# A change to a kernel

A Trainium2 kernel in Tile. Each change is traced through the code before it is run; then its result is given, and at the end why.

## The inputs

From the reference program:

~~~python
kernel_name = 'mk_decoder_preln_d2_seqx_r4_165c09'
~~~

The reference program's inputs, by name, type and shape:

~~~text
x: float32 [16, 128, 256]
ctx_1024: float32 [16, 128, 256]
itok_Bx1xSx1_0_63: int32 [16, 1, 128, 1]
mask_BxSxS2_bf0: bool [16, 128, 128]
L0_attn_qk: float32 [256, 256]
L0_attn_ov: float32 [256, 256]
L0_xattn_Wq: float32 [256, 256]
L0_xattn_bq: float32 [256]
L0_xattn_Wk: float32 [256, 256]
L0_xattn_bk: float32 [256]
L0_xattn_Wv: float32 [256, 256]
L0_xattn_bv: float32 [256]
L0_ffn_w_router: float32 [256, 16]
L0_ffn_b_router: float32 [16]
L0_ffn_w1: float32 [1024, 256]
L0_ffn_b1: float32 [1024]
L0_ffn_w2: float32 [256, 1024]
L0_ffn_b2: float32 [256]
L1_attn_w_qkv: float32 [768, 256]
L1_attn_b_qkv: float32 [768]
L1_attn_w_o: float32 [256, 256]
L1_attn_b_o: float32 [256]
L1_xattn_ln_q_w: float32 [256]
L1_xattn_ln_q_b: float32 [256]
L1_xattn_w_q: float32 [256, 256]
L1_xattn_b_q: float32 [256]
L1_xattn_ln_k_w: float32 [256]
L1_xattn_ln_k_b: float32 [256]
L1_xattn_w_k: float32 [256, 256]
L1_xattn_b_k: float32 [256]
L1_xattn_ln_v_w: float32 [256]
L1_xattn_ln_v_b: float32 [256]
L1_xattn_w_v: float32 [256, 256]
L1_xattn_b_v: float32 [256]
L1_xattn_ln_o_w: float32 [256]
L1_xattn_ln_o_b: float32 [256]
L1_xattn_w_o: float32 [256, 256]
L1_xattn_b_o: float32 [256]
L1_ffn_gate_weight: float32 [8, 256]
L1_ffn_w_gate: float32 [8, 128, 256]
L1_ffn_w_up: float32 [8, 128, 256]
L1_ffn_w_down: float32 [8, 256, 128]
L1_ffn_ws_gate: float32 [256, 256]
L1_ffn_ws_up: float32 [256, 256]
L1_ffn_ws_down: float32 [256, 256]
~~~

## The kernel

This version passes the check below.

~~~python
from contextlib import ExitStack
import numpy as np
import concourse.bass as bass
import concourse.tile as tile
from concourse import mybir
from concourse._compat import with_exitstack
F32 = mybir.dt.float32
I32 = mybir.dt.int32
U8 = mybir.dt.uint8
AF = mybir.ActivationFunctionType
ALU = mybir.AluOpType
AX = mybir.AxisListType
B, S, D = 16, 128, 256
P = 128
DC = D // P
G = 4
NG = B // G
GT = G * S
H, HD = 16, 16
HC = P // HD
HA = HD + 1
NB, TOPB = 16, 4
BPC = P // 64
NE, TOPE = 8, 2
FLT_MAX = float(np.finfo(np.float32).max)
NEG_FILL = -10000000.0
EPS = 1e-05
C_IDENT, C_ROT, C_COSK, C_SINK, C_COSQ, C_SINQ, C_CAUSAL = (i * P for i in range(7))
C_HEADS = 7 * P
C_TRI16 = C_HEADS + HC
C_TRI8 = C_TRI16 + NB * NB
C_ALL = C_TRI8 + NE * NE
COLS = [
    ("L0_xattn_bq", 2), ("L0_xattn_bk", 2), ("L0_ffn_b1", 8), ("L1_attn_b_q", 2), ("L1_attn_b_k", 2),
    ("L1_xattn_ln_q_w", 2), ("L1_xattn_ln_q_b", 2), ("L1_xattn_ln_k_w", 2), ("L1_xattn_ln_k_b", 2),
    ("L1_xattn_ln_v_w", 2), ("L1_xattn_ln_v_b", 2), ("L1_xattn_ln_o_w", 2), ("L1_xattn_ln_o_b", 2),
    ("L1_xattn_b_q", 2), ("L1_xattn_b_k", 2),
]
ROWS = [
    ("L0_xattn_bv", D), ("L0_ffn_b2", D), ("L1_attn_b_v", D), ("L1_attn_b_o", D),
    ("L1_xattn_b_v", D), ("L1_xattn_b_o", D), ("L0_ffn_b_router", NB),
]
def _places(items):
    at, out = 0, {}
    for name, n in items:
        out[name] = (at, at + n)
        at += n
    return out, at
COL_AT, N_COLS = _places(COLS)
ROW_AT, N_ROWS = _places(ROWS)
@with_exitstack
def decoder(ctx: ExitStack, tc: tile.TileContext, a: dict, out: bass.AP):
    nc = tc.nc
    PSUM = bass.MemoryType.PSUM
    keep = ctx.enter_context(tc.tile_pool(name="keep", bufs=1))
    wts = ctx.enter_context(tc.tile_pool(name="wts", bufs=1))
    work = ctx.enter_context(tc.tile_pool(name="work", bufs=2))
    small = ctx.enter_context(tc.tile_pool(name="small", bufs=4))
    ps_big = ctx.enter_context(tc.tile_pool(name="ps_big", bufs=2, space=PSUM))
    ps_mid = ctx.enter_context(tc.tile_pool(name="ps_mid", bufs=2, space=PSUM))
    ps_out = ctx.enter_context(tc.tile_pool(name="ps_out", bufs=2, space=PSUM))
    consts = keep.tile([P, C_ALL], F32, name="consts")
    nc.sync.dma_start(consts, a["consts"])
    x = [keep.tile([P, G, D], F32, name=f"x{g}") for g in range(NG)]
    c = [keep.tile([P, G, D], F32, name=f"c{g}") for g in range(NG)]
    cols = keep.tile([P, N_COLS], F32, name="cols")
    rows = keep.tile([P, N_ROWS], F32, name="rows")
    mask = keep.tile([P, B, S], U8, name="mask")
    cell_q = keep.tile([P, B], I32, name="cell_q")
    def load(name, n_chunks, width, tag, bufs=None):
        t = wts.tile([P, n_chunks, width], F32, tag=tag, name=name, bufs=bufs)
        nc.sync.dma_start(t, a[name])
        return t
    def load_seqs(dst, src, g):
        nc.sync.dma_start(dst[g], src[g * G : (g + 1) * G].rearrange("b s d -> s b d"))
    load_seqs(x, a["x"], 0)
    qk = load("qk", DC, D, "wa", 8)
    ov = load("ov", DC, D, "wa", 8)
    for g in range(1, NG):
        load_seqs(x, a["x"], g)
    nc.sync.dma_start(cols, a["cols"])
    nc.sync.dma_start(rows, a["rows"].partition_broadcast(P))
    nc.sync.dma_start(mask, a["mask"])
    for g in range(NG):
        load_seqs(c, a["ctx"], g)
    nc.sync.dma_start(cell_q, a["cell_q"])
    ident = consts[:, C_IDENT : C_IDENT + P]
    rot = consts[:, C_ROT : C_ROT + P]
    causal = consts[:, C_CAUSAL : C_CAUSAL + P]
    heads = consts[:, C_HEADS : C_HEADS + HC]
    def col(name, i):
        at = COL_AT[name][0] + i
        return cols[:, at : at + 1]
    def row(name):
        return rows[:, slice(*ROW_AT[name])]
    fill = keep.tile([P, 1], F32, name="fill")
    nc.vector.memset(fill, NEG_FILL)
    power = keep.tile([P, G], F32, name="power")
    nc.vector.memset(power, -0.5)
    def over_heads(t):
        return t.unsqueeze(1).to_broadcast([P, HC, t.shape[-1]])
    def along(t, n):
        return t.unsqueeze(2).to_broadcast([t.shape[0], t.shape[1], n])
    def normalise(src):
        mv = small.tile([P, G, 2], F32, tag="mv", name="mv")
        for j in range(G):
            st = small.tile([P, 6], F32, tag="st", name="st")
            nc.vector.bn_stats(st, src[:, j, :])
            nc.vector.bn_aggr(mv[:, j, :], st)
        rstd = small.tile([P, G], F32, tag="rstd", name="rstd")
        nc.gpsimd.tensor_scalar(rstd, mv[:, :, 1], EPS, None, ALU.add)
        nc.gpsimd.tensor_tensor(rstd, rstd, power, ALU.pow)
        xn = work.tile([P, G, D], F32, tag="xn", name="xn", bufs=3)
        for j in range(G):
            nc.vector.tensor_scalar(
                xn[:, j, :], src[:, j, :], mv[:, j, 0:1], rstd[:, j : j + 1], ALU.subtract, ALU.mult
            )
        return xn
    def transposed_psum(src):
        t = ps_big.tile([P, DC, GT], F32, tag="big", name="tps")
        for d in range(DC):
            for j in range(G):
                nc.tensor.transpose(t[:, d, j * S : (j + 1) * S], src[:, j, d * P : (d + 1) * P], ident)
        return t
    def transposed(src, tag="xnT"):
        t = transposed_psum(src)
        sb = work.tile([P, DC, GT], F32, tag=tag, name="srcT")
        nc.scalar.copy(sb, t)
        return sb
    def project_T(w, at, xT, evacuate):
        for e in range(DC):
            ps = ps_mid.tile([P, GT], F32, tag="mid", name="pj")
            for d in range(DC):
                nc.tensor.matmul(
                    ps, w[:, d, at + e * P : at + (e + 1) * P], xT[:, d, :], start=d == 0, stop=d == DC - 1
                )
            evacuate(e, ps)
    def project(w, at, xT, j):
        ps = ps_out.tile([P, D], F32, tag="out", name="pr")
        for d in range(DC):
            nc.tensor.matmul(
                ps, xT[:, d, j * S : (j + 1) * S], w[:, d, at : at + D], start=d == 0, stop=d == DC - 1
            )
        return ps
    def queries(w, at, xT, bias, scale):
        qT = work.tile([P, DC, GT], F32, tag="qkT", name="qT", bufs=3)
        project_T(
            w, at, xT,
            lambda e, ps: nc.vector.tensor_scalar(qT[:, e, :], ps, col(bias, e), scale, ALU.add, ALU.mult),
        )
        return qT
    def keys(w, at, xT, bias):
        kT = work.tile([P, DC, GT], F32, tag="qkT", name="kT", bufs=3)
        project_T(
            w, at, xT,
            lambda e, ps: nc.scalar.activation(kT[:, e, :], ps, AF.Identity, bias=col(bias, e)),
        )
        return kT
    def values(w, at, xT, bias):
        v = work.tile([P, G, H, HA], F32, tag="v", name="v")
        nc.gpsimd.memset(v[:, :, :, HD:HA], 1.0)
        for j in range(G):
            ps = project(w, at, xT, j)
            nc.vector.tensor_tensor(
                v[:, j, :, 0:HD],
                ps.rearrange("p (h e) -> p h e", e=HD),
                row(bias).rearrange("p (h e) -> p h e", e=HD),
                ALU.add,
            )
        return v
    def attention(qT, kT, v, j, masked=None, cap=None):
        o = ps_out.tile([P, H, HA], F32, tag="out", name="o")
        for e in range(DC):
            kb = work.tile([P, HC, S], F32, tag="kb", name="kb", bufs=5)
            nc.gpsimd.tensor_tensor(
                kb, over_heads(kT[:, e, j * S : (j + 1) * S]), along(heads, S), ALU.mult
            )
            s = ps_big.tile([P, HC, S], F32, tag="big", name="s")
            for n in range(2):
                nc.tensor.matmul(
                    s[:, 4 * n : 4 * n + 4, :], qT[:, e, j * S : (j + 1) * S], kb[:, 4 * n : 4 * n + 4, :],
                    start=True, stop=True,
                )
            p = work.tile([P, HC, S], F32, tag="p", name="p", bufs=3)
            if masked is not None:
                nc.vector.copy_predicated(
                    s, over_heads(masked), fill.unsqueeze(2).to_broadcast([P, HC, S])
                )
            if cap is not None:
                nc.vector.tensor_tensor(p, s, over_heads(cap), ALU.min)
                s = p
            m = small.tile([P, HC], F32, tag="m", name="m")
            nc.vector.tensor_reduce(m, s, AX.X, ALU.max)
            nc.vector.tensor_tensor(p, s, along(m, S), ALU.subtract)
            nc.scalar.activation(p, p, AF.Exp)
            pT = work.tile([P, HC, S], F32, tag="pT", name="pT")
            for n in range(2):
                t = ps_mid.tile([P, 4, S], F32, tag="mid", name="pt")
                for h in range(4):
                    nc.tensor.transpose(t[:, h, :], p[:, 4 * n + h, :], ident)
                nc.scalar.copy(pT[:, 4 * n : 4 * n + 4, :], t)
            for h in range(HC):
                nc.tensor.matmul(
                    o[:, e * HC + h, :], pT[:, h, :], v[:, j, e * HC + h, :], start=True, stop=True
                )
        r = small.tile([P, H], F32, tag="r", name="r")
        nc.vector.reciprocal(r, o[:, :, HD])
        on = work.tile([P, H, HD], F32, tag="on", name="on", bufs=3)
        nc.vector.tensor_tensor(on, o[:, :, 0:HD], along(r, HD), ALU.mult)
        return on
    def top_k(scores, n, k, tri_at):
        tri = consts[:, tri_at : tri_at + n * n].rearrange("p (e f) -> p e f", f=n)
        shape = [P, G, n, n]
        other = scores.unsqueeze(2).to_broadcast(shape)
        own = scores.unsqueeze(3).to_broadcast(shape)
        gt = work.tile(shape, F32, tag="p", name="gt", bufs=3)
        eq = work.tile(shape, F32, tag="p", name="eq", bufs=3)
        nc.vector.tensor_tensor(gt, other, own, ALU.is_gt)
        nc.vector.tensor_tensor(eq, other, own, ALU.is_equal)
        nc.gpsimd.tensor_tensor(eq, eq, tri.unsqueeze(1).to_broadcast(shape), ALU.mult)
        nc.gpsimd.tensor_tensor(gt, gt, eq, ALU.add)
        rank = small.tile([P, G, n], F32, tag=f"rank{n}", name="rank")
        nc.vector.tensor_reduce(rank, gt, AX.X, ALU.add)
        sel = small.tile([P, G, n], F32, tag=f"sel{n}", name="sel")
        nc.vector.tensor_scalar(sel, rank, float(k), None, ALU.is_lt)
        return sel
    def per_token_T(t, n):
        ps = ps_mid.tile([n, GT], F32, tag="mid", name="ptt")
        for j in range(G):
            nc.tensor.matmul(ps[:, j * S : (j + 1) * S], t[:, j, :], ident, start=True, stop=True)
        sb = small.tile([n, GT], F32, tag="ptT", name="ptT", bufs=2)
        nc.scalar.copy(sb, ps)
        return sb
    def router(w, xT, n):
        ps = ps_out.tile([P, G, n], F32, tag="out", name="rt")
        for j in range(G):
            for d in range(DC):
                nc.tensor.matmul(
                    ps[:, j, :], xT[:, d, j * S : (j + 1) * S], w[:, d, :], start=d == 0, stop=d == DC - 1
                )
        return ps
    w_q0 = load("L0_q", DC, D, "wa", 8)
    w_k0 = load("L0_k", DC, D, "wa", 8)
    w_v0 = load("L0_v", DC, D, "wa", 8)
    for g in range(NG):
        xn = normalise(x[g])
        xT = transposed(xn)
        qT = work.tile([P, DC, GT], F32, tag="qkT", name="qT0", bufs=3)
        project_T(qk, 0, xT, lambda e, ps: nc.scalar.mul(qT[:, e, :], ps, 0.0625))
        for j in range(G):
            js = slice(j * S, (j + 1) * S)
            v = work.tile([P, D], F32, tag="v1", name="v1")
            nc.scalar.copy(v, project(ov, 0, xT, j))
            s = ps_mid.tile([P, S], F32, tag="mid", name="s0")
            for d in range(DC):
                nc.tensor.matmul(s, qT[:, d, js], xT[:, d, js], start=d == 0, stop=d == DC - 1)
            p = work.tile([P, S], F32, tag="p0", name="p0")
            nc.vector.tensor_tensor(p, s, causal, ALU.min)
            m = small.tile([P, 1], F32, tag="m0", name="m0")
            nc.vector.tensor_reduce(m, p, AX.X, ALU.max, negate=True)
            total = small.tile([P, 1], F32, tag="total", name="total")
            nc.scalar.activation(p, p, AF.Exp, bias=m, accum_out=total)
            t = ps_mid.tile([P, S], F32, tag="mid", name="pt0")
            nc.tensor.transpose(t, p, ident)
            pT = work.tile([P, S], F32, tag="pT0", name="pT0")
            nc.scalar.copy(pT, t)
            o = ps_out.tile([P, D], F32, tag="out", name="o0")
            nc.tensor.matmul(o, pT, v, start=True, stop=True)
            r = small.tile([P, 1], F32, tag="r0", name="r0")
            nc.vector.reciprocal(r, total)
            nc.vector.scalar_tensor_tensor(x[g][:, j, :], o, r, x[g][:, j, :], ALU.mult, ALU.add)
    w1 = load("L0_w1", DC, 4 * D, "f1")
    w2 = load("L0_w2", 8, D, "f2")
    w_r0 = load("L0_router", DC, NB, "r0")
    for g in range(NG):
        cT = transposed(c[g], tag="cT")
        kT = keys(w_k0, 0, cT, "L0_xattn_bk")
        v = values(w_v0, 0, cT, "L0_xattn_bv")
        xT = transposed(normalise(x[g]))
        qT = queries(w_q0, 0, xT, "L0_xattn_bq", 0.25)
        for j in range(G):
            on = attention(qT, kT, v, j, masked=mask[:, g * G + j, :])
            nc.gpsimd.tensor_tensor(
                x[g][:, j, :], x[g][:, j, :], on.rearrange("p h e -> p (h e)"), ALU.add
            )
    w_qkv = load("L1_qkv", DC, 3 * D, "w3")
    blocks = wts.tile([NB, NB, P // BPC], F32, tag="f3", name="blocks")
    nc.vector.tensor_copy(blocks, along(ident[0:NB, 0:NB], P // BPC))
    w_o1 = load("L1_o", DC, D, "wa", 8)
    for g in range(NG):
        xT = transposed(normalise(x[g]))
        rt = router(w_r0, xT, NB)
        pr = small.tile([P, G, NB], F32, tag="pr", name="pr")
        nc.vector.tensor_tensor(
            pr, rt, row("L0_ffn_b_router").unsqueeze(1).to_broadcast([P, G, NB]), ALU.add
        )
        m = small.tile([P, G], F32, tag="mr", name="mr")
        nc.vector.tensor_reduce(m, pr, AX.X, ALU.max)
        nc.vector.tensor_tensor(pr, pr, along(m, NB), ALU.subtract)
        nc.scalar.activation(pr, pr, AF.Exp)
        nc.vector.tensor_reduce(m, pr, AX.X, ALU.add)
        nc.vector.reciprocal(m, m)
        nc.vector.tensor_tensor(pr, pr, along(m, NB), ALU.mult)
        selT = per_token_T(top_k(pr, NB, TOPB, C_TRI16), NB)
        for j in range(G):
            nc.gpsimd.tensor_tensor(x[g][:, j, :], x[g][:, j, :], row("L0_ffn_b2"), ALU.add)
        hm = []
        for f in range(8):
            if f % 2 == 0:
                hm.append(work.tile([P, 2, GT], F32, tag="kb", name="hm", bufs=5))
            hp = ps_big.tile([P, 2, GT], F32, tag="big", name="hp")
            for d in range(DC):
                nc.tensor.matmul(
                    hp[:, 0, :], w1[:, d, f * P : (f + 1) * P], xT[:, d, :], start=d == 0, stop=d == DC - 1
                )
            nc.tensor.matmul(
                hp[:, 1, :],
                blocks[:, f * BPC : (f + 1) * BPC, :].rearrange("k e r -> k (e r)"),
                selT, start=True, stop=True,
            )
            hr = work.tile([P, GT], F32, tag="tmp", name="hr", bufs=3)
            nc.scalar.activation(hr, hp[:, 0, :], AF.Relu, bias=col("L0_ffn_b1", f))
            nc.vector.tensor_tensor(hm[-1][:, f % 2, :], hp[:, 1, :], hr, ALU.mult)
        for j in range(G):
            y = ps_out.tile([P, D], F32, tag="out", name="y0")
            for f in range(8):
                nc.tensor.matmul(
                    y, hm[f // 2][:, f % 2, j * S : (j + 1) * S], w2[:, f, :], start=f == 0, stop=f == 7
                )
            nc.vector.tensor_tensor(x[g][:, j, :], x[g][:, j, :], y, ALU.add)
    w_q2 = load("L1_xq", DC, D, "wa", 8)
    w_k2 = load("L1_xk", DC, D, "wa", 8)
    w_v2 = load("L1_xv", DC, D, "wa", 8)
    w_o2 = load("L1_xo", DC, D, "wa", 8)
    w_gate = load("L1_gate", DC, NE * P, "f1")
    w_up = load("L1_up", DC, NE * P, "f2")
    w_down = load("L1_down", NE, D, "f3")
    w_r1 = load("L1_router", DC, NE, "r1")
    def output_projection(on, w, g, j, gain=None, bias=None):
        t = ps_mid.tile([P, DC, S], F32, tag="mid", name="ot")
        for d in range(DC):
            nc.tensor.transpose(t[:, d, :], on[:, d * P : (d + 1) * P], ident)
        oT = work.tile([P, DC, S], F32, tag="oT", name="oT")
        if gain is None:
            nc.scalar.copy(oT, t)
        else:
            for d in range(DC):
                nc.scalar.activation(
                    oT[:, d, :], t[:, d, :], AF.Identity, bias=col(bias, d), scale=col(gain, d)
                )
        y = project(w, 0, oT, 0)
        nc.vector.tensor_tensor(x[g][:, j, :], x[g][:, j, :], y, ALU.add)
    for g in range(NG):
        xn = normalise(x[g])
        xT = transposed(xn)
        qT = queries(w_qkv, 0, xT, "L1_attn_b_q", 0.0625)
        kT = keys(w_qkv, D, xT, "L1_attn_b_k")
        v = values(w_qkv, 2 * D, xT, "L1_attn_b_v")
        for j in range(G):
            nc.gpsimd.tensor_tensor(xn[:, j, :], xn[:, j, :], row("L1_attn_b_o"), ALU.add)
            nc.gpsimd.tensor_tensor(x[g][:, j, :], x[g][:, j, :], xn[:, j, :], ALU.add)
        for j in range(G):
            on = attention(qT, kT, v, j)
            output_projection(on.rearrange("p h e -> p (h e)"), w_o1, g, j)
    def rotate(t, cos_at, sin_at):
        over = lambda at: consts[:, at : at + P].unsqueeze(1).to_broadcast([P, G, S])
        for e in range(DC):
            ps = ps_mid.tile([P, G, S], F32, tag="mid", name="rps")
            nc.tensor.matmul(ps, rot, t[:, e, :], start=True, stop=True)
            rs = work.tile([P, G, S], F32, tag="tmp", name="rs", bufs=3)
            nc.vector.tensor_tensor(rs, ps, over(sin_at), ALU.mult)
            te = t[:, e, :].rearrange("p (g s) -> p g s", s=S)
            nc.gpsimd.tensor_tensor(te, te, over(cos_at), ALU.mult)
            nc.gpsimd.tensor_tensor(te, te, rs, ALU.add)
    for g in range(NG):
        ct = transposed_psum(normalise(c[g]))
        kin = work.tile([P, DC, GT], F32, tag="cT", name="kin")
        vin = work.tile([P, DC, GT], F32, tag="cT", name="vin")
        for d in range(DC):
            for dst, n in ((kin, "k"), (vin, "v")):
                nc.scalar.activation(
                    dst[:, d, :], ct[:, d, :], AF.Identity,
                    bias=col(f"L1_xattn_ln_{n}_b", d), scale=col(f"L1_xattn_ln_{n}_w", d),
                )
        kT = keys(w_k2, 0, kin, "L1_xattn_b_k")
        rotate(kT, C_COSK, C_SINK)
        v = values(w_v2, 0, vin, "L1_xattn_b_v")
        qt = transposed_psum(normalise(normalise(x[g])))
        qin = work.tile([P, DC, GT], F32, tag="xnT", name="qin")
        for d in range(DC):
            nc.scalar.activation(
                qin[:, d, :], qt[:, d, :], AF.Identity,
                bias=col("L1_xattn_ln_q_b", d), scale=col("L1_xattn_ln_q_w", d),
            )
        qT = queries(w_q2, 0, qin, "L1_xattn_b_q", 0.25)
        rotate(qT, C_COSQ, C_SINQ)
        cell_k = work.tile([P, GT], I32, tag="cell_k", name="cell_k", bufs=1)
        nc.sync.dma_start(cell_k, a["cell_k"][:, g * GT : (g + 1) * GT].partition_broadcast(P))
        on = work.tile([P, G, D], F32, tag="xn", name="on4", bufs=3)
        for j in range(G):
            b = g * G + j
            cap = work.tile([P, S], F32, tag="cap", name="cap")
            nc.vector.tensor_scalar(
                cap, cell_k[:, j * S : (j + 1) * S], cell_q[:, b : b + 1], -0.5, ALU.is_equal, ALU.add
            )
            nc.vector.scalar_tensor_tensor(cap, cap, FLT_MAX, causal, ALU.mult, ALU.min)
            o = attention(qT, kT, v, j, cap=cap)
            nc.gpsimd.tensor_tensor(x[g][:, j, :], x[g][:, j, :], row("L1_xattn_b_o"), ALU.add)
            nc.gpsimd.tensor_copy(on[:, j, :], o.rearrange("p h e -> p (h e)"))
        onn = normalise(on)
        for j in range(G):
            output_projection(onn[:, j, :], w_o2, g, j, "L1_xattn_ln_o_w", "L1_xattn_ln_o_b")
    w_shared = load("L1_shared", DC, 3 * D, "w3")
    for g in range(NG):
        xT = transposed(normalise(x[g]))
        rt = router(w_r1, xT, NE)
        sc = small.tile([P, G, NE], F32, tag="sc", name="sc")
        nc.scalar.activation(sc, rt, AF.Sigmoid)
        sel = top_k(sc, NE, TOPE, C_TRI8)
        nc.vector.tensor_tensor(sel, sel, sc, ALU.mult)
        den = small.tile([P, G], F32, tag="den", name="den")
        nc.vector.tensor_reduce(den, sel, AX.X, ALU.add)
        nc.vector.tensor_scalar(den, den, 1e-20, None, ALU.add)
        nc.vector.reciprocal(den, den)
        nc.vector.tensor_tensor(sel, sel, along(den, NE), ALU.mult)
        nc.vector.tensor_scalar(sel, sel, 2.5, None, ALU.mult)
        wT = per_token_T(sel, NE)
        hm = []
        for f in range(NE + DC):
            if f % 2 == 0:
                hm.append(work.tile([P, 2, GT], F32, tag="kb", name="hm1", bufs=5))
            if f < NE:
                pair = (w_gate, f * P), (w_up, f * P)
            else:
                pair = (w_shared, (f - NE) * P), (w_shared, D + (f - NE) * P)
            gu = ps_big.tile([P, 2, GT], F32, tag="big", name="gu")
            for n, (w, at) in enumerate(pair):
                for d in range(DC):
                    nc.tensor.matmul(
                        gu[:, n, :], w[:, d, at : at + P], xT[:, d, :], start=d == 0, stop=d == DC - 1
                    )
            h = hm[-1][:, f % 2, :]
            sg = work.tile([P, GT], F32, tag="tmp", name="sg", bufs=3)
            nc.scalar.activation(sg, gu[:, 0, :], AF.Sigmoid)
            nc.vector.tensor_tensor(sg, gu[:, 0, :], sg, ALU.mult)
            nc.vector.tensor_tensor(h, gu[:, 1, :], sg, ALU.mult)
            if f < NE:
                wb = ps_mid.tile([P, GT], F32, tag="mid", name="wb")
                nc.tensor.matmul(wb, ident[0:NE, f : f + 1].to_broadcast([NE, P]), wT, start=True, stop=True)
                nc.vector.tensor_tensor(h, wb, h, ALU.mult)
        for j in range(G):
            y = ps_out.tile([P, D], F32, tag="out", name="y1")
            for f in range(NE + DC):
                down = w_down[:, f, :] if f < NE else w_shared[:, f - NE, 2 * D :]
                nc.tensor.matmul(
                    y, hm[f // 2][:, f % 2, j * S : (j + 1) * S], down, start=f == 0, stop=f == NE + DC - 1
                )
            nc.vector.tensor_tensor(x[g][:, j, :], x[g][:, j, :], y, ALU.add)
        nc.sync.dma_start(out[g * G : (g + 1) * G].rearrange("b s d -> s b d"), x[g])
def _constants():
    t = np.zeros((P, C_ALL), np.float32)
    t[:, C_IDENT : C_IDENT + P] = np.eye(P)
    for i in range(0, P, 2):
        t[i + 1, C_ROT + i] = -1.0
        t[i, C_ROT + i + 1] = 1.0
    inv = (1.0 / np.float32(10000.0) ** (np.arange(0, HD, 2, dtype=np.float32) / np.float32(HD))).astype(np.float32)
    inv = np.tile(np.repeat(inv, 2), HC)[:, None]
    at = np.arange(S, dtype=np.float32)[None, :]
    for cos_at, sin_at, pos in ((C_COSK, C_SINK, at), (C_COSQ, C_SINQ, at - np.float32(64))):
        angle = (pos * inv).astype(np.float32).astype(np.float64)
        t[:, cos_at : cos_at + S] = np.cos(angle)
        t[:, sin_at : sin_at + S] = np.sin(angle)
    t[:, C_CAUSAL : C_CAUSAL + S] = np.where(np.tril(np.ones((S, S), bool)), FLT_MAX, -FLT_MAX)
    t[:, C_HEADS : C_HEADS + HC] = np.arange(P)[:, None] // HD == np.arange(HC)[None, :]
    for n, at in ((NB, C_TRI16), (NE, C_TRI8)):
        t[:, at : at + n * n] = np.tril(np.ones((n, n)), -1).reshape(1, n * n)
    return t
def _layout(i):
    def chunks(w):
        w = np.asarray(w)
        return np.ascontiguousarray(w.reshape(-1, P, w.shape[1]).transpose(1, 0, 2))
    def chunks_T(w):
        return chunks(np.asarray(w).T)
    b_qkv = np.asarray(i["L1_attn_b_qkv"])
    flat = dict(i, L1_attn_b_q=b_qkv[:D], L1_attn_b_k=b_qkv[D : 2 * D], L1_attn_b_v=b_qkv[2 * D :])
    cell = np.asarray(i["itok_Bx1xSx1_0_63"]).reshape(B, S)
    down = np.asarray(i["L1_ffn_w_down"])
    return {
        "consts": _constants(),
        "x": np.ascontiguousarray(i["x"]),
        "ctx": np.ascontiguousarray(i["ctx_1024"]),
        "mask": np.ascontiguousarray(np.asarray(i["mask_BxSxS2_bf0"]).transpose(1, 0, 2)).view(np.uint8),
        "cell_q": np.ascontiguousarray(cell.T),
        "cell_k": np.ascontiguousarray(cell.reshape(1, B * S)),
        "cols": np.concatenate([np.asarray(flat[n]).reshape(-1, P).T for n, _ in COLS], 1),
        "rows": np.concatenate([np.asarray(flat[n]).reshape(1, -1) for n, _ in ROWS], 1),
        "qk": chunks(i["L0_attn_qk"]),
        "ov": chunks(i["L0_attn_ov"]),
        "L0_q": chunks_T(i["L0_xattn_Wq"]),
        "L0_k": chunks_T(i["L0_xattn_Wk"]),
        "L0_v": chunks_T(i["L0_xattn_Wv"]),
        "L0_router": chunks(i["L0_ffn_w_router"]),
        "L0_w1": chunks_T(i["L0_ffn_w1"]),
        "L0_w2": chunks_T(i["L0_ffn_w2"]),
        "L1_qkv": chunks_T(i["L1_attn_w_qkv"]),
        "L1_o": chunks_T(i["L1_attn_w_o"]),
        "L1_xq": chunks_T(i["L1_xattn_w_q"]),
        "L1_xk": chunks_T(i["L1_xattn_w_k"]),
        "L1_xv": chunks_T(i["L1_xattn_w_v"]),
        "L1_xo": chunks_T(i["L1_xattn_w_o"]),
        "L1_router": chunks_T(i["L1_ffn_gate_weight"]),
        "L1_gate": chunks_T(np.asarray(i["L1_ffn_w_gate"]).reshape(NE * P, D)),
        "L1_up": chunks_T(np.asarray(i["L1_ffn_w_up"]).reshape(NE * P, D)),
        "L1_down": np.ascontiguousarray(down.transpose(2, 0, 1)),
        "L1_shared": np.concatenate([chunks_T(i[f"L1_ffn_ws_{n}"]) for n in ("gate", "up", "down")], 2),
    }
def kernel(**inputs):
    import concourse.bacc as bacc
    from concourse.bass_utils import run_bass_kernel_spmd
    nc = bacc.Bacc("TRN2", target_bir_lowering=False, num_devices=1)
    arrays, aps = {}, {}
    for name, v in _layout(inputs).items():
        arrays[f"in_{name}"] = v
        aps[name] = nc.dram_tensor(f"in_{name}", v.shape, mybir.dt.from_np(v.dtype), kind="ExternalInput").ap()
    out = nc.dram_tensor("out_x", (B, S, D), F32, kind="ExternalOutput").ap()
    with tile.TileContext(nc) as tc:
        decoder(tc, aps, out)
    r = run_bass_kernel_spmd(nc, [arrays], core_ids=[0])
    return r.results[0]["out_x"]
~~~

## The check

Each version is built for the chip and then run in the instruction-level simulator with its race detector on. The run must end, and the outputs must be finite and agree with the reference within bounds. A version can fail by a data race, a semaphore race, a deadlock, NaN or inf, wrong values, a read of memory that it has not written, or a refusal by the build. The simulator fills memory that was never written with NaN and refuses most reads of bytes that still belong to an earlier tile. Tile gives a tile its slot at its first write; tiles of one tag take their slots in the order in which the code first writes them, while other ready work may be reordered; a deadlock over slots is found when the kernel is built.

## Change 1, to the kernel above

~~~diff
--- before.py
+++ after.py
@@ -65,7 +65,8 @@
     c = [keep.tile([P, G, D], F32, name=f"c{g}") for g in range(NG)]
     cols = keep.tile([P, N_COLS], F32, name="cols")
     rows = keep.tile([P, N_ROWS], F32, name="rows")
-    mask = keep.tile([P, B, S], U8, name="mask")
+    mask_words = keep.tile([P, B, S // 4], I32, name="mask_words")
+    mask = mask_words.bitcast(U8)
     cell_q = keep.tile([P, B], I32, name="cell_q")
     def load(name, n_chunks, width, tag, bufs=None):
         t = wts.tile([P, n_chunks, width], F32, tag=tag, name=name, bufs=bufs)
@@ -80,7 +81,7 @@
         load_seqs(x, a["x"], g)
     nc.sync.dma_start(cols, a["cols"])
     nc.sync.dma_start(rows, a["rows"].partition_broadcast(P))
-    nc.sync.dma_start(mask, a["mask"])
+    nc.sync.dma_start(mask_words, a["mask"])
     for g in range(NG):
         load_seqs(c, a["ctx"], g)
     nc.sync.dma_start(cell_q, a["cell_q"])
@@ -168,7 +169,7 @@
                 ALU.add,
             )
         return v
-    def attention(qT, kT, v, j, masked=None, cap=None):
+    def attention(qT, kT, v, j, masked=None, cap=None, to=None):
         o = ps_out.tile([P, H, HA], F32, tag="out", name="o")
         for e in range(DC):
             kb = work.tile([P, HC, S], F32, tag="kb", name="kb", bufs=5)
@@ -205,9 +206,12 @@
                 )
         r = small.tile([P, H], F32, tag="r", name="r")
         nc.vector.reciprocal(r, o[:, :, HD])
-        on = work.tile([P, H, HD], F32, tag="on", name="on", bufs=3)
-        nc.vector.tensor_tensor(on, o[:, :, 0:HD], along(r, HD), ALU.mult)
-        return on
+        if to is None:
+            to = work.tile([P, D], F32, tag="on", name="on", bufs=3)
+        nc.vector.tensor_tensor(
+            to.rearrange("p (h e) -> p h e", e=HD), o[:, :, 0:HD], along(r, HD), ALU.mult
+        )
+        return to
     def top_k(scores, n, k, tri_at):
         tri = consts[:, tri_at : tri_at + n * n].rearrange("p (e f) -> p e f", f=n)
         shape = [P, G, n, n]
@@ -280,9 +284,7 @@
         qT = queries(w_q0, 0, xT, "L0_xattn_bq", 0.25)
         for j in range(G):
             on = attention(qT, kT, v, j, masked=mask[:, g * G + j, :])
-            nc.gpsimd.tensor_tensor(
-                x[g][:, j, :], x[g][:, j, :], on.rearrange("p h e -> p (h e)"), ALU.add
-            )
+            nc.gpsimd.tensor_tensor(x[g][:, j, :], x[g][:, j, :], on, ALU.add)
     w_qkv = load("L1_qkv", DC, 3 * D, "w3")
     blocks = wts.tile([NB, NB, P // BPC], F32, tag="f3", name="blocks")
     nc.vector.tensor_copy(blocks, along(ident[0:NB, 0:NB], P // BPC))
@@ -361,7 +363,7 @@
             nc.gpsimd.tensor_tensor(x[g][:, j, :], x[g][:, j, :], xn[:, j, :], ALU.add)
         for j in range(G):
             on = attention(qT, kT, v, j)
-            output_projection(on.rearrange("p h e -> p (h e)"), w_o1, g, j)
+            output_projection(on, w_o1, g, j)
     def rotate(t, cos_at, sin_at):
         over = lambda at: consts[:, at : at + P].unsqueeze(1).to_broadcast([P, G, S])
         for e in range(DC):
@@ -404,13 +406,14 @@
                 cap, cell_k[:, j * S : (j + 1) * S], cell_q[:, b : b + 1], -0.5, ALU.is_equal, ALU.add
             )
             nc.vector.scalar_tensor_tensor(cap, cap, FLT_MAX, causal, ALU.mult, ALU.min)
-            o = attention(qT, kT, v, j, cap=cap)
+            attention(qT, kT, v, j, cap=cap, to=on[:, j, :])
             nc.gpsimd.tensor_tensor(x[g][:, j, :], x[g][:, j, :], row("L1_xattn_b_o"), ALU.add)
-            nc.gpsimd.tensor_copy(on[:, j, :], o.rearrange("p h e -> p (h e)"))
         onn = normalise(on)
         for j in range(G):
             output_projection(onn[:, j, :], w_o2, g, j, "L1_xattn_ln_o_w", "L1_xattn_ln_o_b")
     w_shared = load("L1_shared", DC, 3 * D, "w3")
+    experts = keep.tile([NE, NE, P], F32, name="experts")
+    nc.vector.tensor_copy(experts, along(ident[0:NE, 0:NE], P))
     for g in range(NG):
         xT = transposed(normalise(x[g]))
         rt = router(w_r1, xT, NE)
@@ -446,7 +449,7 @@
             nc.vector.tensor_tensor(h, gu[:, 1, :], sg, ALU.mult)
             if f < NE:
                 wb = ps_mid.tile([P, GT], F32, tag="mid", name="wb")
-                nc.tensor.matmul(wb, ident[0:NE, f : f + 1].to_broadcast([NE, P]), wT, start=True, stop=True)
+                nc.tensor.matmul(wb, experts[:, f, :], wT, start=True, stop=True)
                 nc.vector.tensor_tensor(h, wb, h, ALU.mult)
         for j in range(G):
             y = ps_out.tile([P, D], F32, tag="out", name="y1")
@@ -489,7 +492,7 @@
         "consts": _constants(),
         "x": np.ascontiguousarray(i["x"]),
         "ctx": np.ascontiguousarray(i["ctx_1024"]),
-        "mask": np.ascontiguousarray(np.asarray(i["mask_BxSxS2_bf0"]).transpose(1, 0, 2)).view(np.uint8),
+        "mask": np.ascontiguousarray(np.asarray(i["mask_BxSxS2_bf0"]).transpose(1, 0, 2)).view(np.int32),
         "cell_q": np.ascontiguousarray(cell.T),
         "cell_k": np.ascontiguousarray(cell.reshape(1, B * S)),
         "cols": np.concatenate([np.asarray(flat[n]).reshape(-1, P).T for n, _ in COLS], 1),
~~~

### Trace

1. The hunks in order.
- `mask` [P, 16, 128] U8 becomes `mask_words` [P, 16, 32] I32, plus a `bitcast(U8)` view.
- The mask DMA now writes `mask_words`.
- `attention` gains `to`; tag "on" becomes [P, D]; the last multiply writes `to`.
- Two callers drop the `rearrange` of `on`.
- In the L1 cross attention, `to=on[:, j, :]` replaces the GpSimd `tensor_copy`.
- A new `keep` tile `experts` [8, 8, 128] F32 is filled by VectorE and used as the stationary operand in place of a broadcast of `ident`.
- The host array for the mask is viewed as int32.

2. Mask bytes. The host array is contiguous [S, B, S] of one-byte elements, since the old `.view(np.uint8)` kept its shape. As int32 it is [128, 16, 32], which matches `mask_words`: 16 * 32 * 4 = 2048 bytes per partition, as before. The U8 view is [128, 16, 128]. For g=0, j=0, `mask[:, 0, :]` covers bytes 0 to 127; for g=1, j=2, row 6 covers bytes 768 to 895; for g=3, j=3, row 15 covers bytes 1920 to 2047. No byte is reordered, and source and destination of the DMA are both I32, so there is no cast on the sync queue.

3. Who writes the view's bytes before `copy_predicated` reads them? `nc.sync.dma_start(mask_words, a["mask"])` covers all of the tile, and `mask` is a view of that same tile, so the dependency falls on the same bytes. The name `mask` is still bound before its use. This hunk holds.

4. The `to` path with `to is None`. `work.tile([P, D], tag="on", bufs=3)` is 256 * 4 = 1024 bytes, the same as [P, 16, 16]. `to.rearrange("p (h e) -> p h e", e=HD)` gives [P, 16, 16], matching `o[:, :, 0:HD]` and `along(r, HD)`. One input is in PSUM and `r` is in SBUF, so VectorE has only one PSUM tensor input. L0 then adds [P, D] to [P, D], and `output_projection` slices columns 0:128 and 128:256. Values are unchanged.

5. The `to=on[:, j, :]` path. Each j writes columns j*256 to j*256+255 of the "xn" tile; j=0, 1, 2 and 3 fill all 1024 elements before `normalise(on)` reads them.
- Can the earlier first write jam the "xn" slots? Per group the order is the tile from `normalise(c[g])`, two from the nested `normalise`, `on4`, then the one from `onn`, over 3 slots.
- `on4` takes the slot of the first, whose readers are the transposes of `transposed_psum`, already issued ahead. `onn` takes the second's slot, whose reader is the outer `normalise`. Neither waits on something later, so there is no cycle.
- The removed GpSimd copy only moved the same values. `x[g]` is still touched by the bias add, and that does not read `on`. Closed.

6. The `experts` values. `along(ident[0:8, 0:8], 128)` is [8, 8, 128], with `experts[k, f, r] = ident[k, f]`. For f=0, `experts[:, 0, :]` is [8, 128] with row 0 all ones; for f=4 row 4 is ones; for f=7 row 7 is ones. With `wT` [8, 512], the matmul yields row f of `wT` on 128 partitions, as the old broadcast did. Operands start at partition 0, output 512 fp32 is one bank. The writer is `nc.vector.tensor_copy` ahead of the loop. Correct as arithmetic.

7. Does `experts` fit? It costs 8 * 128 * 4 = 4096 bytes per partition, and its having only 8 partitions does not shrink that, because those bytes are reserved on all partitions. All pools stay open until the end through `ctx.enter_context`, so everything is summed. Small tiles are rounded up to 32 bytes.

`keep` before the change:
- consts 1224 * 4 = 4896
- x 4 * 4096 = 16384, and c 16384
- cols 36 * 4 = 144, rounded to 160
- rows (6 * 256 + 16) * 4 = 6208
- mask 2048, cell_q 64, fill 32, power 32

Sum 46208.

`wts`:
- "wa" 8 * 2048 = 16384
- "f1" 8192, "f2" 8192, "f3" max(4096, 8192) = 8192
- "w3" 2 * 768 * 4 = 6144
- "r0" 128, "r1" 64

Sum 47296.

8. `work`:
- xn 3 * 4096 = 12288
- xnT 8192, cT 8192
- qkT 12288
- v 2 * 4352 = 8704
- kb 5 * 4096 = 20480
- p 12288, pT 8192
- on 3072, v1 2048, p0 1024, pT0 1024
- tmp 3 * 2048 = 6144
- oT 2048, cell_k 2048, cap 1024

Sum 109056.

`small`, four slots each: mv, st, rstd, m, m0, total, r0, mr and den at 32 make 288; r 64; rank16, sel16 and pr at 256 make 768; rank8, sel8 and sc at 128 make 384. That is 1504 * 4 = 6016, plus ptT 2 * 2048 = 4096. Sum 10112.

9. Total before: 46208 + 47296 + 109056 + 10112 = 212672. The Trainium skill's SBUF page gives 224 KiB active per partition on trn2, less 16 KiB of DMA-descriptor scratch, about 208 KiB usable, that is 229376 - 16384 = 212992 bytes. The passing version is then 320 bytes under. With `experts`, 212672 + 4096 = 216768, which is 3776 bytes over.

10. Does any hunk give space back? `mask_words` is 2048 as `mask` was, and `mask` is only a view; tag "on" stays 1024 a slot; dropping the copy frees no tile. Could `experts` share a slot? It has its own name in `keep`, with no shared tag, unlike `blocks`, which shares "f3". Rounding cannot matter much: without it the total drops by only a few hundred bytes, against 3776 over. The only escape would be an allocator that ignores the scratch.

11. Weighing. The mask view, the `to` path and the expert selector all keep their values and order. The one fault is space: `keep.tile([NE, NE, P], F32, name="experts")` pushes the per-partition sum past 212992 bytes on every schedule, and it is met while building. The forecast is that the build refuses the kernel for lack of SBUF.

Verdict before the run: the build refuses it (chance of passing: 7 in 100).

### Result

The version was refused by the build.

~~~text
ValueError: Not enough space for pool "small" with 9.875 kb per partition, max_allocated=0 in MemoryType.SB. There was 6.03125 kb per partition left
  Pool allocated at kernel.py:58
  line 530, in kernel: decoder(tc, aps, out)
~~~

## Trying a fix

Steps 7 to 9 found it: `experts` adds 4096 bytes to `keep`. The message's "small" needs 9.875 kb, step 8's 10112 bytes, against 6.03125 kb left: 3936 short, 160 above step 9's figure. The repair can reuse idle bytes; tag "cT" has 4096-byte slots, idle by then.

~~~diff
--- before.py
+++ after.py
@@ -413,5 +413,5 @@
             output_projection(onn[:, j, :], w_o2, g, j, "L1_xattn_ln_o_w", "L1_xattn_ln_o_b")
     w_shared = load("L1_shared", DC, 3 * D, "w3")
-    experts = keep.tile([NE, NE, P], F32, name="experts")
+    experts = work.tile([NE, NE, P], F32, tag="cT", name="experts")
     nc.vector.tensor_copy(experts, along(ident[0:NE, 0:NE], P))
     for g in range(NG):
~~~

Tag "cT" keeps two slots of 4096 bytes, so 6.03125 kb plus 4 kb leaves 10272 bytes for a pool of 10112. The copy into `experts` waits for the last reader of an earlier `kin`, and no later tile asks for "cT", so no cycle arises. The margin is only 160 bytes. The remaining risk is a fault of the `bitcast` mask or the `to` path that the refusal hid. Chance of passing: 91 in 100.

The patched version passed the check.

The run confirms that the build accepts the layout and that the whole of change 1, the `bitcast` mask and the `to` path included, passes together; no hunk was tested alone, and the patched version was not run on a chip. The patch cures the fault: `experts` no longer adds bytes of its own. It gives up the early fill, since the copy now waits for the readers of an earlier `kin`.

## Why change 1 failed

The deciding rule is that the slots of all open pools must fit together in each partition's usable bytes, and a tile counts there at its full free size however few partitions it has. The limit is, to within 160 bytes, the one that step 9 takes from the SBUF page. Before the change these lines were safe because the selector was a broadcast view of `ident`, inside `consts`, and took no bytes of its own.

On a chip. The build refuses this version, so no program exists and nothing reaches a chip.

The trace in hindsight. The forecast was right, and for the right cause; steps 7 to 9 decided it.

Step 9, "3776 bytes over": the message gives 3936. Step 9, "320 bytes under": by the message's figures the version before the change had 160 to spare. Step 10 repeats "3776 over". The tile sums recount as written, so the 160 bytes lie in the limit or in an allocation that is not printed; no run shows which.

The result settles step 10's doubt about an allocator that ignores the scratch. The patched version leaves the mask view, the `to` path and the `experts` matmul untouched, and it passes, which supports steps 2 to 6.

To carry over. When a change adds a tag, a slot or a larger tile to a kernel whose pools nearly fill SBUF, add up every tag times its slots in bytes per partition, and count a tile with few partitions at its full per-partition size.
